# A change to a kernel

A Trainium2 kernel in Tile. Each change is traced through the code before it is run; then its result is given, and at the end why.

## The kernel

This version passes the check below.

~~~python
from contextlib import ExitStack
import concourse.bass as bass
import concourse.tile as tile
from concourse import mybir
from concourse._compat import with_exitstack
from concourse.masks import make_identity
F32 = mybir.dt.float32
I32 = mybir.dt.int32
U32 = mybir.dt.uint32
AF = mybir.ActivationFunctionType
OP = mybir.AluOpType
AX = mybir.AxisListType
PSUM = bass.MemoryType.PSUM
DRAM = bass.MemoryType.DRAM
P = 128
NJ = 8
EG = P * NJ
PAD_DST = 1 << 20
NDEG = 8
EPS = 1e-5
TG = 3
def bcast(ap, n):
    return bass.AP(tensor=ap.tensor, offset=ap.offset, ap=[[0, P], [1, n]])
@with_exitstack
def gnn_moe(ctx, tc, x, src, dst, Ws1, Wn1, gb1, Ws2, Wn2, gb2, Wg, W1, b1, W2, b2, gamma, beta, out):
    nc = tc.nc
    N, D = x.shape
    E = src.shape[0]
    NE = Wg.shape[1]
    C = D // P
    H = W1.shape[2]
    HC = H // P
    NB = (N + P - 1) // P
    G = (E + EG - 1) // EG
    rows = [min(P, N - b * P) for b in range(NB)]
    assert D == 512 and H == 512 and NE == 8 and G <= P
    max_trips = (N - 1) // P
    dram = ctx.enter_context(tc.tile_pool(name="dram", bufs=1, space=DRAM))
    z1 = dram.tile([N, D], F32, name="z1")
    z2 = dram.tile([N, D], F32, name="z2")
    W_AGG1 = D + NDEG
    agg1 = dram.tile([N + P, W_AGG1], F32, name="agg1")
    agg2 = dram.tile([N + P, D], F32, name="agg2")
    consts = ctx.enter_context(tc.tile_pool(name="consts", bufs=1, side="left"))
    ident = consts.tile([P, P], F32, name="ident")
    make_identity(nc, ident)
    iota_row = consts.tile([P, P], F32, name="iota_row")
    nc.gpsimd.iota(iota_row, pattern=[[1, P]], base=0, channel_multiplier=0,
                   allow_small_or_imprecise_dtypes=True)
    iota_p = consts.tile([P, 1], F32, name="iota_p")
    nc.gpsimd.iota(iota_p, pattern=[[0, 1]], base=0, channel_multiplier=1,
                   allow_small_or_imprecise_dtypes=True)
    ones = consts.tile([P, P], F32, name="ones")
    nc.vector.memset(ones, 1.0)
    eps = consts.tile([P, 1], F32, name="eps")
    nc.vector.memset(eps, EPS)
    cnt = consts.tile([P, NB], F32, name="cnt")
    rcnt = consts.tile([P, NB], F32, name="rcnt")
    g_ctx = ExitStack()
    edges = g_ctx.enter_context(tc.tile_pool(name="edges", bufs=1, side="right"))
    rel = edges.tile([P, G, NJ], F32, name="rel")
    srcT = edges.tile([P, G, NJ], I32, name="srcT")
    base = edges.tile([P, G], F32, name="base")
    rowidx = edges.tile([P, G], I32, name="rowidx")
    woff = edges.tile([P, 1], F32, name="woff")
    trips = edges.tile([1, 1], I32, name="trips")
    def edge_tables():
        with tc.tile_pool(name="prep", bufs=1, side="right") as prep, \
                tc.tile_pool(name="prep_ps", bufs=2, space=PSUM) as pps:
            full = E // EG
            raw = {}
            for name, ap, pad in (("dst", dst, PAD_DST), ("src", src, 0)):
                t = prep.tile([G, EG], I32, name=f"{name}_i")
                if full < G:
                    nc.gpsimd.memset(t, pad)
                nc.sync.dma_start(t[:full], ap[: full * EG].rearrange("(g e) -> g e", e=EG))
                if full < G:
                    rest = E - full * EG
                    nc.sync.dma_start(t[full:G, :rest], ap[full * EG :].rearrange("(g e) -> g e", g=1))
                f = prep.tile([G, EG], F32, name=f"{name}_f")
                nc.vector.tensor_copy(f, t)
                raw[name] = f
            d = raw["dst"]
            lo = prep.tile([G, 1], F32, name="lo")
            nc.vector.tensor_reduce(lo, d, AX.X, OP.min)
            kept = prep.tile([G, EG], F32, name="kept")
            nc.vector.scalar_tensor_tensor(kept, d, float(PAD_DST), d, op0=OP.is_lt, op1=OP.mult)
            span = prep.tile([G, 1], F32, name="span")
            nc.vector.tensor_reduce(span, kept, AX.X, OP.max)
            nc.vector.tensor_sub(span, span, lo)
            diag = prep.tile([G, G], F32, name="diag")
            nc.vector.tensor_scalar(diag, ident[:G, :G], lo, None, op0=OP.mult)
            pb = pps.tile([P, G], F32, name="pb")
            nc.tensor.matmul(pb, ones[:G, :], diag, start=True, stop=True)
            nc.vector.tensor_copy(base, pb)
            nc.vector.tensor_scalar(rowidx, base, iota_p, None, op0=OP.add)
            pw = pps.tile([1, G], F32, name="pw")
            nc.tensor.matmul(pw, span, ident[:G, :G], start=True, stop=True)
            widest = prep.tile([1, 1], F32, name="widest")
            nc.vector.tensor_reduce(widest, pw, AX.X, OP.max)
            widest_i = prep.tile([1, 1], I32, name="widest_i")
            nc.vector.tensor_copy(widest_i, widest)
            nc.vector.tensor_scalar(trips, widest_i, 7, None, op0=OP.logical_shift_right)
            for j in range(NJ):
                s = slice(j * P, (j + 1) * P)
                pd = pps.tile([P, G], F32, name="pd")
                nc.tensor.transpose(pd, d[:, s], ident[:G, :G])
                nc.vector.tensor_sub(rel[:, :, j], pd, base)
                pr = pps.tile([P, G], F32, name="pr")
                nc.tensor.transpose(pr, raw["src"][:, s], ident[:G, :G])
                nc.vector.tensor_copy(srcT[:, :, j], pr)
    edge_tables()
    n_trips = nc.values_load(trips[0:1, 0:1], min_val=0, max_val=max_trips)
    def norm_stats(pool, t, n):
        st = pool.tile([P, 6], F32, name="st")
        nc.vector.bn_stats(st[:n], t)
        mv = pool.tile([P, 2], F32, name="mv")
        nc.vector.bn_aggr(mv[:n], st[:n])
        rs = pool.tile([P, 1], F32, name="rs")
        nc.scalar.activation(rs[:n], mv[:n, 1:2], AF.Sqrt, bias=eps[:n], scale=1.0)
        nc.vector.reciprocal(rs[:n], rs[:n])
        return mv, rs
    def add_tiles(pool, psp, z, src_of, rel_of, count, between=None):
        pa = psp.tile([P, D], F32, name="pa")
        pn = psp.tile([P, NDEG], F32, name="pn") if count else None
        for j in range(NJ):
            rows_j = pool.tile([P, D], F32, name="rows_j", bufs=12)
            nc.gpsimd.indirect_dma_start(
                out=rows_j, out_offset=None, in_=z[:, :],
                in_offset=bass.IndirectOffsetOnAxis(ap=src_of(j), axis=0))
            hot = pool.tile([P, P], F32, name="hot", bufs=6)
            nc.vector.tensor_scalar(hot, iota_row, rel_of(j), None, op0=OP.is_equal)
            nc.tensor.matmul(pa, hot, rows_j, start=(j == 0), stop=(j == NJ - 1))
            if count:
                nc.tensor.matmul(pn, hot, ones[:, :NDEG], start=(j == 0), stop=(j == NJ - 1))
            if j == 3 and between is not None:
                between()
        width = W_AGG1 if count else D
        part = pool.tile([P, width], F32, name="part", bufs=2)
        nc.scalar.copy(part[:, :D], pa)
        if count:
            nc.vector.tensor_copy(part[:, D:], pn)
        return part
    def add_rows(agg, part, idx):
        nc.gpsimd.indirect_dma_start(
            out=agg[:, :], out_offset=bass.IndirectOffsetOnAxis(ap=idx, axis=0),
            in_=part, in_offset=None, compute_op=OP.add)
    def aggregate(z, agg, count, tag):
        with tc.tile_pool(name=f"ag{tag}", bufs=1, side="right") as pool, \
                tc.tile_pool(name=f"agp{tag}", bufs=2, space=PSUM) as psp:
            last = [None]
            def flush():
                if last[0] is not None:
                    g, part = last[0]
                    add_rows(agg, part, rowidx[:, g : g + 1])
                    last[0] = None
            for g in range(G):
                part = add_tiles(pool, psp, z, lambda j: srcT[:, g, j : j + 1],
                                 lambda j: rel[:, g, j : j + 1], count, flush)
                last[0] = (g, part)
            flush()
            nc.vector.memset(woff, 0.0)
            with tc.For_i(0, n_trips):
                nc.vector.tensor_scalar(woff, woff, float(P), None, op0=OP.add)
                with tc.For_i(0, G) as g:
                    rel_w = pool.tile([P, NJ], F32, name="rel_w")
                    nc.vector.tensor_scalar(
                        rel_w, rel[:, bass.ds(g, 1), :].rearrange("p g j -> p (g j)"), woff, None,
                        op0=OP.subtract)
                    src_w = pool.tile([P, NJ], I32, name="src_w")
                    nc.vector.tensor_copy(
                        src_w, srcT[:, bass.ds(g, 1), :].rearrange("p g j -> p (g j)"))
                    at = pool.tile([P, 1], F32, name="at")
                    nc.vector.tensor_scalar(at, base[:, bass.ds(g, 1)], woff, float(N),
                                            op0=OP.add, op1=OP.min)
                    idx_w = pool.tile([P, 1], I32, name="idx_w")
                    nc.vector.tensor_tensor(idx_w, at, iota_p, OP.add)
                    part = add_tiles(pool, psp, z, lambda j: src_w[:, j : j + 1],
                                     lambda j: rel_w[:, j : j + 1], count)
                    add_rows(agg, part, idx_w[:, 0:1])
    l_ctx = ExitStack()
    lay = l_ctx.enter_context(tc.tile_pool(name="lay", bufs=1, side="right"))
    def load_w(w, name):
        t = lay.tile([P, C, D], F32, name=name)
        nc.scalar.dma_start(t, w.rearrange("(c p) f -> p c f", p=P))
        return t
    def load_b(b, name):
        t = lay.tile([P, D], F32, name=name)
        nc.scalar.dma_start(t, bcast(b, D))
        return t
    wn1, ws1 = load_w(Wn1, "wn1"), load_w(Ws1, "ws1")
    bb1 = load_b(gb1, "bb1")
    self1 = [lay.tile([P, D], F32, name=f"self1_{b}") for b in range(NB)]
    zero = lay.tile([P, W_AGG1], F32, name="zero")
    nc.gpsimd.memset(zero, 0.0)
    for b in range(NB):
        nc.scalar.dma_start(agg1[b * P : (b + 1) * P, :], zero)
    left = N + P - NB * P
    nc.scalar.dma_start(agg1[NB * P :, :], zero[:left])
    nc.scalar.dma_start(agg2[N:, :], zero[:, :D])
    def transposed(pool, psp, t, n, func):
        pt = psp.tile([P, C, P], F32, name="pt")
        for c in range(C):
            nc.tensor.transpose(pt[:, c, :n], t[:n, c * P : (c + 1) * P], ident[:n, :n])
        tT = pool.tile([P, C, P], F32, name="tT")
        nc.scalar.activation(tT[:, :, :n], pt[:, :, :n], func)
        return tT
    def project(psp, tT, n, w, name):
        pp = psp.tile([P, D], F32, name=name)
        for c in range(C):
            nc.tensor.matmul(pp[:n], tT[:, c, :n], w[:, c, :], start=(c == 0), stop=(c == C - 1))
        return pp
    def batches():
        b = 0
        while b < NB:
            m = 1
            while m < 4 and b + m < NB and rows[b + m] == P:
                m += 1
            if rows[b] < P:
                m = 1
            yield b, m
            b += m
    with tc.tile_pool(name="l1", bufs=2, side="right") as pool, \
            tc.tile_pool(name="l1p", bufs=2, space=PSUM) as psp:
        for b0, m in batches():
            n = rows[b0]
            r = slice(b0 * P, b0 * P + m * n)
            xt = pool.tile([P, 4, D], F32, name="xt")
            nc.sync.dma_start(xt[:n, :m], x[r].rearrange("(t p) d -> p t d", p=n))
            zt = pool.tile([P, 4, D], F32, name="zt")
            for t in range(m):
                mv, rs = norm_stats(pool, xt[:n, t], n)
                xn = pool.tile([P, D], F32, name="xn")
                nc.vector.tensor_scalar(xn[:n], xt[:n, t], mv[:n, 0:1], rs[:n], op0=OP.subtract, op1=OP.mult)
                tT = transposed(pool, psp, xn, n, AF.Copy)
                pz = project(psp, tT, n, wn1, "pz")
                nc.scalar.copy(zt[:n, t], pz[:n])
                pself = project(psp, tT, n, ws1, "pself")
                nc.vector.tensor_add(self1[b0 + t][:n], pself[:n], bb1[:n])
            nc.sync.dma_start(z1[r].rearrange("(t p) d -> p t d", p=n), zt[:n, :m])
    aggregate(z1, agg1, True, 1)
    with tc.tile_pool(name="l2w", bufs=1, side="right") as l2w, \
            tc.tile_pool(name="l2", bufs=3, side="right") as pool, \
            tc.tile_pool(name="l2p", bufs=2, space=PSUM) as psp:
        lay = l2w
        wn2, ws2 = load_w(Wn2, "wn2"), load_w(Ws2, "ws2")
        bb2 = load_b(gb2, "bb2")
        for b in range(NB):
            n = rows[b]
            r = slice(b * P, b * P + n)
            a = pool.tile([P, W_AGG1], F32, name="a")
            nc.sync.dma_start(a[:n], agg1[r, :])
            nc.vector.tensor_scalar(cnt[:n, b : b + 1], a[:n, D : D + 1], 1.0, None, op0=OP.max)
            nc.vector.reciprocal(rcnt[:n, b : b + 1], cnt[:n, b : b + 1])
            h = pool.tile([P, D], F32, name="h")
            nc.vector.scalar_tensor_tensor(h[:n], a[:n, :D], rcnt[:n, b : b + 1], self1[b][:n],
                                           op0=OP.mult, op1=OP.add)
            tT = transposed(pool, psp, h, n, AF.Relu)
            pz = project(psp, tT, n, wn2, "pz")
            zt = pool.tile([P, D], F32, name="zt")
            nc.scalar.copy(zt[:n], pz[:n])
            nc.sync.dma_start(z2[r], zt[:n])
            pself = project(psp, tT, n, ws2, "pself")
            s = pool.tile([P, D], F32, name="s")
            nc.vector.tensor_add(s[:n], pself[:n], bb2[:n])
            sc = pool.tile([P, D], F32, name="sc")
            nc.scalar.activation(sc[:n], s[:n], AF.Copy, scale=cnt[:n, b : b + 1])
            nc.sync.dma_start(agg2[r], sc[:n])
    l_ctx.close()
    wp = ctx.enter_context(tc.tile_pool(name="wp", bufs=1, side="left"))
    wg = wp.tile([P, C, NE], F32, name="wg")
    nc.sync.dma_start(wg, Wg.rearrange("(c p) e -> p c e", p=P))
    w1 = [wp.tile([P, C, H], F32, name=f"w1_{e}") for e in range(NE)]
    w2 = [wp.tile([P, HC, D], F32, name=f"w2_{e}") for e in range(NE)]
    for e in range(NE):
        nc.sync.dma_start(w1[e], W1[e].rearrange("(c p) h -> p c h", p=P))
        nc.sync.dma_start(w2[e], W2[e].rearrange("(c p) d -> p c d", p=P))
    b2b = wp.tile([P, NE, D], F32, name="b2b")
    nc.sync.dma_start(b2b.rearrange("p e d -> p (e d)"), bcast(b2, NE * D))
    gmb = wp.tile([P, NE, D], F32, name="gmb")
    nc.sync.dma_start(gmb.rearrange("p e d -> p (e d)"), bcast(gamma, NE * D))
    bet = wp.tile([NE, D], F32, name="bet")
    nc.sync.dma_start(bet, beta)
    b1T = wp.tile([P, NE * HC], F32, name="b1T")
    with tc.tile_pool(name="b1s", bufs=1, side="right") as pool, \
            tc.tile_pool(name="b1p", bufs=1, space=PSUM) as psp:
        b1r = pool.tile([NE * HC, P], F32, name="b1r")
        nc.sync.dma_start(b1r, b1.rearrange("e (c p) -> (e c) p", p=P))
        pt = psp.tile([P, NE * HC], F32, name="pt")
        nc.tensor.transpose(pt, b1r, ident[: NE * HC, : NE * HC])
        nc.vector.tensor_copy(b1T, pt)
    aggregate(z2, agg2, False, 2)
    g_ctx.close()
    io = ctx.enter_context(tc.tile_pool(name="io", bufs=2, side="right"))
    sm = ctx.enter_context(tc.tile_pool(name="sm", bufs=2, side="right"))
    ps_t = ctx.enter_context(tc.tile_pool(name="ps_t", bufs=2, space=PSUM))
    ps_s = ctx.enter_context(tc.tile_pool(name="ps_s", bufs=1, space=PSUM))
    ps_h = ctx.enter_context(tc.tile_pool(name="ps_h", bufs=2, space=PSUM))
    ps_y = ctx.enter_context(tc.tile_pool(name="ps_y", bufs=3, space=PSUM))
    def begin(b0, m):
        acc = io.tile([P, TG, D], F32, name="acc")
        xT = io.tile([P, C, TG * P], F32, name="xT")
        gates = sm.tile([P, TG, NE], F32, name="gates")
        for t in range(m):
            b = b0 + t
            n = rows[b]
            r = slice(b * P, b * P + n)
            nc.sync.dma_start(acc[:n, t], x[r])
            a = io.tile([P, D], F32, name="a", bufs=1)
            nc.sync.dma_start(a[:n], agg2[r])
            nc.scalar.activation(a[:n], a[:n], AF.Relu, scale=rcnt[:n, b : b + 1])
            nc.vector.tensor_add(acc[:n, t], acc[:n, t], a[:n])
            mv, rs = norm_stats(sm, acc[:n, t], n)
            xn = io.tile([P, D], F32, name="y", bufs=3)
            nc.vector.tensor_scalar(xn[:n], acc[:n, t], mv[:n, 0:1], rs[:n], op0=OP.subtract, op1=OP.mult)
            pt = ps_t.tile([P, C, P], F32, name="pt")
            for c in range(C):
                nc.tensor.transpose(pt[:, c, :n], xn[:n, c * P : (c + 1) * P], ident[:n, :n])
            nc.scalar.copy(xT[:, :, t * P : t * P + n], pt[:, :, :n])
            pl = ps_s.tile([P, D], F32, name="pl")
            for c in range(C):
                nc.tensor.matmul(pl[:n, :NE], xT[:, c, t * P : t * P + n], wg[:, c, :],
                                 start=(c == 0), stop=(c == C - 1))
            lg = sm.tile([P, NE], F32, name="lg")
            nc.vector.tensor_copy(lg[:n], pl[:n, :NE])
            top = sm.tile([P, 8], F32, name="top")
            nc.vector.max(top[:n], lg[:n])
            ti = sm.tile([P, 8], U32, name="ti")
            nc.vector.max_index(ti[:n], top[:n], lg[:n])
            tf = sm.tile([P, 2], F32, name="tf")
            nc.vector.tensor_copy(tf[:n], ti[:n, 0:2])
            w = sm.tile([P, 4], F32, name="w")
            nc.vector.tensor_sub(w[:n, 0:1], top[:n, 1:2], top[:n, 0:1])
            nc.scalar.activation(w[:n, 1:2], w[:n, 0:1], AF.Exp)
            nc.vector.tensor_scalar(w[:n, 2:3], w[:n, 1:2], 1.0, None, op0=OP.add)
            nc.vector.reciprocal(w[:n, 2:3], w[:n, 2:3])
            nc.vector.tensor_mul(w[:n, 3:4], w[:n, 1:2], w[:n, 2:3])
            second = sm.tile([P, NE], F32, name="second")
            nc.vector.tensor_scalar(gates[:n, t], iota_row[:n, :NE], tf[:n, 0:1], w[:n, 2:3],
                                    op0=OP.is_equal, op1=OP.mult)
            nc.vector.tensor_scalar(second[:n], iota_row[:n, :NE], tf[:n, 1:2], w[:n, 3:4],
                                    op0=OP.is_equal, op1=OP.mult)
            nc.vector.tensor_add(gates[:n, t], gates[:n, t], second[:n])
            pg = ps_t.tile([P, C, P], F32, name="pt")
            nc.tensor.transpose(pg[:NE, 0, :n], gates[:n, t], ident[:n, :n])
            gT = sm.tile([NE, P], F32, name="gT")
            nc.vector.tensor_copy(gT[:, :n], pg[:NE, 0, :n])
            pl2 = ps_s.tile([P, D], F32, name="pl")
            nc.tensor.matmul(pl2[:n], gT[:, :n], bet, start=True, stop=True)
            nc.vector.tensor_add(acc[:n, t], acc[:n, t], pl2[:n])
        return acc, xT, gates
    def expert(e, b0, m, acc, xT, gates):
        ntok = sum(rows[b0 : b0 + m])
        hT = []
        for hc in range(HC):
            ph = ps_h.tile([P, TG * P], F32, name="ph")
            for c in range(C):
                nc.tensor.matmul(ph[:, :ntok], w1[e][:, c, hc * P : (hc + 1) * P], xT[:, c, :ntok],
                                 start=(c == 0), stop=(c == C - 1))
            h = io.tile([P, TG * P], F32, name="h", bufs=6)
            nc.scalar.activation(h[:, :ntok], ph[:, :ntok], AF.Relu,
                                 bias=b1T[:, e * HC + hc : e * HC + hc + 1])
            hT.append(h)
        for t in range(m):
            n = rows[b0 + t]
            py = ps_y.tile([P, D], F32, name="py")
            for hc in range(HC):
                nc.tensor.matmul(py[:n], hT[hc][:, t * P : t * P + n], w2[e][:, hc, :],
                                 start=(hc == 0), stop=(hc == HC - 1))
            y = io.tile([P, D], F32, name="y", bufs=3)
            nc.vector.tensor_add(y[:n], py[:n], b2b[:n, e])
            mv, rs = norm_stats(sm, y[:n], n)
            nc.vector.tensor_mul(rs[:n], rs[:n], gates[:n, t, e : e + 1])
            nc.vector.scalar_tensor_tensor(y[:n], y[:n], mv[:n, 0:1], gmb[:n, e],
                                           op0=OP.subtract, op1=OP.mult)
            nc.vector.scalar_tensor_tensor(acc[:n, t], y[:n], rs[:n], acc[:n, t],
                                           op0=OP.mult, op1=OP.add)
    groups = []
    b = 0
    while b < NB:
        m = min(TG, NB - b)
        groups.append((b, m))
        b += m
    ready = begin(*groups[0])
    for i, (b0, m) in enumerate(groups):
        now = ready
        for e in range(NE):
            expert(e, b0, m, *now)
            if e == NE // 2 and i + 1 < len(groups):
                ready = begin(*groups[i + 1])
        for t in range(m):
            n = rows[b0 + t]
            nc.sync.dma_start(out[(b0 + t) * P : (b0 + t) * P + n], now[0][:n, t])
_INS = ["x", "src", "dst", "L0_gnn_W_self1", "L0_gnn_W_neigh1", "L0_gnn_b1", "L0_gnn_W_self2",
        "L0_gnn_W_neigh2", "L0_gnn_b2", "L0_ffn_Wg", "L0_ffn_W1", "L0_ffn_b1", "L0_ffn_W2",
        "L0_ffn_b2", "L0_ffn_gamma", "L0_ffn_beta"]
def kernel(**inputs):
    import numpy as np
    import concourse.bacc as bacc
    from concourse.bass_utils import run_bass_kernel_spmd
    nc = bacc.Bacc("TRN2", target_bir_lowering=False, num_devices=1)
    arrays, args = {}, []
    for name in _INS:
        a = np.ascontiguousarray(inputs[name])
        arrays[f"in_{name}"] = a
        args.append(nc.dram_tensor(f"in_{name}", a.shape, mybir.dt.from_np(a.dtype), kind="ExternalInput").ap())
    shape = arrays["in_x"].shape
    args.append(nc.dram_tensor("out_0", shape, F32, kind="ExternalOutput").ap())
    with tile.TileContext(nc) as tc:
        gnn_moe(tc, *args)
    r = run_bass_kernel_spmd(nc, [arrays], core_ids=[0])
    return r.results[0]["out_0"]
~~~

## The check

Each version is built for the chip and then run in the instruction-level simulator with its race detector on. The run must end, and the outputs must be finite and agree with the reference within bounds. A version can fail by a data race, a semaphore race, a deadlock, NaN or inf, wrong values, a read of memory that it has not written, or a refusal by the build. The simulator fills memory that was never written with NaN and refuses most reads of bytes that still belong to an earlier tile. Tile gives a tile its slot at its first write; tiles of one tag take their slots in the order in which the code first writes them, while other ready work may be reordered; a deadlock over slots is found when the kernel is built.

## Change 1, to the kernel above

~~~diff
--- before.py
+++ after.py
@@ -18,7 +18,6 @@
 PAD_DST = 1 << 20
 NDEG = 8
 EPS = 1e-5
-TG = 3
 def bcast(ap, n):
     return bass.AP(tensor=ap.tensor, offset=ap.offset, ap=[[0, P], [1, n]])
 @with_exitstack
@@ -267,130 +266,239 @@
             nc.scalar.activation(sc[:n], s[:n], AF.Copy, scale=cnt[:n, b : b + 1])
             nc.sync.dma_start(agg2[r], sc[:n])
     l_ctx.close()
+    KD = C * H
     wp = ctx.enter_context(tc.tile_pool(name="wp", bufs=1, side="left"))
     wg = wp.tile([P, C, NE], F32, name="wg")
     nc.sync.dma_start(wg, Wg.rearrange("(c p) e -> p c e", p=P))
-    w1 = [wp.tile([P, C, H], F32, name=f"w1_{e}") for e in range(NE)]
-    w2 = [wp.tile([P, HC, D], F32, name=f"w2_{e}") for e in range(NE)]
+    w1 = wp.tile([P, NE * KD], F32, name="w1")
+    w2 = wp.tile([P, NE * KD], F32, name="w2")
     for e in range(NE):
-        nc.sync.dma_start(w1[e], W1[e].rearrange("(c p) h -> p c h", p=P))
-        nc.sync.dma_start(w2[e], W2[e].rearrange("(c p) d -> p c d", p=P))
-    b2b = wp.tile([P, NE, D], F32, name="b2b")
-    nc.sync.dma_start(b2b.rearrange("p e d -> p (e d)"), bcast(b2, NE * D))
-    gmb = wp.tile([P, NE, D], F32, name="gmb")
-    nc.sync.dma_start(gmb.rearrange("p e d -> p (e d)"), bcast(gamma, NE * D))
+        s = slice(e * KD, (e + 1) * KD)
+        nc.sync.dma_start(w1[:, s].rearrange("p (c h) -> p c h", c=C), W1[e].rearrange("(c p) h -> p c h", p=P))
+        nc.sync.dma_start(w2[:, s].rearrange("p (c d) -> p c d", c=HC), W2[e].rearrange("(c p) d -> p c d", p=P))
     bet = wp.tile([NE, D], F32, name="bet")
     nc.sync.dma_start(bet, beta)
-    b1T = wp.tile([P, NE * HC], F32, name="b1T")
-    with tc.tile_pool(name="b1s", bufs=1, side="right") as pool, \
-            tc.tile_pool(name="b1p", bufs=1, space=PSUM) as psp:
-        b1r = pool.tile([NE * HC, P], F32, name="b1r")
-        nc.sync.dma_start(b1r, b1.rearrange("e (c p) -> (e c) p", p=P))
-        pt = psp.tile([P, NE * HC], F32, name="pt")
-        nc.tensor.transpose(pt, b1r, ident[: NE * HC, : NE * HC])
-        nc.vector.tensor_copy(b1T, pt)
     aggregate(z2, agg2, False, 2)
     g_ctx.close()
+    R = NB * P + P
+    NT = (2 * N + NE * (P - 1)) // P
+    xs = dram.tile([NE * R, D], F32, name="xs")
+    ys = dram.tile([NE * R, D], F32, name="ys")
+    accs = dram.tile([N, D], F32, name="accs")
+    rt = ctx.enter_context(tc.tile_pool(name="rt", bufs=1, side="left"))
+    slot = rt.tile([P, NB, 2], I32, name="slot")
+    wts = rt.tile([P, NB, 2], F32, name="wts")
+    off = rt.tile([1, NT], I32, name="off")
+    eof = rt.tile([1, NT], I32, name="eof")
+    fill = rt.tile([P, NE], F32, name="fill")
+    first = rt.tile([P, NE], F32, name="first")
+    nc.vector.tensor_scalar(first, iota_row[:, :NE], float(R), None, op0=OP.mult)
+    nc.vector.tensor_copy(fill, first)
+    def free_of(inst, group):
+        tc.declare_no_dep(inst.ins, group=group, reason="distinct rows")
+        tc.add_to_no_dep_group(group, inst.ins)
+    def route(b, pool, psp, tri, zero):
+        n = rows[b]
+        r = slice(b * P, b * P + n)
+        acc = pool.tile([P, D], F32, name="acc")
+        nc.sync.dma_start(acc[:n], x[r])
+        a = pool.tile([P, D], F32, name="a")
+        nc.sync.dma_start(a[:n], agg2[r])
+        nc.scalar.activation(a[:n], a[:n], AF.Relu, scale=rcnt[:n, b : b + 1])
+        nc.vector.tensor_add(acc[:n], acc[:n], a[:n])
+        mv, rs = norm_stats(pool, acc[:n], n)
+        xn = pool.tile([P, D], F32, name="xn")
+        nc.vector.tensor_scalar(xn[:n], acc[:n], mv[:n, 0:1], rs[:n], op0=OP.subtract, op1=OP.mult)
+        pt = psp.tile([P, C, P], F32, name="pt")
+        for c in range(C):
+            nc.tensor.transpose(pt[:, c, :n], xn[:n, c * P : (c + 1) * P], ident[:n, :n])
+        xT = pool.tile([P, C, P], F32, name="xT")
+        nc.scalar.copy(xT[:, :, :n], pt[:, :, :n])
+        pl = psp.tile([P, NE], F32, name="pl")
+        for c in range(C):
+            nc.tensor.matmul(pl[:n], xT[:, c, :n], wg[:, c, :], start=(c == 0), stop=(c == C - 1))
+        lg = pool.tile([P, NE], F32, name="lg")
+        nc.vector.tensor_copy(lg[:n], pl[:n])
+        top = pool.tile([P, 8], F32, name="top")
+        nc.vector.max(top[:n], lg[:n])
+        ti = pool.tile([P, 8], U32, name="ti")
+        nc.vector.max_index(ti[:n], top[:n], lg[:n])
+        tf = pool.tile([P, 2], F32, name="tf")
+        nc.vector.tensor_copy(tf[:n], ti[:n, 0:2])
+        w = pool.tile([P, 2], F32, name="w")
+        nc.vector.tensor_sub(w[:n, 0:1], top[:n, 1:2], top[:n, 0:1])
+        nc.scalar.activation(w[:n, 1:2], w[:n, 0:1], AF.Exp)
+        nc.vector.tensor_scalar(w[:n, 0:1], w[:n, 1:2], 1.0, None, op0=OP.add)
+        nc.vector.reciprocal(wts[:n, b, 0:1], w[:n, 0:1])
+        nc.vector.tensor_mul(wts[:n, b, 1:2], w[:n, 1:2], wts[:n, b, 0:1])
+        eq = pool.tile([P, 2, NE], F32, name="eq")
+        for k in range(2):
+            nc.vector.tensor_scalar(eq[:n, k], iota_row[:n, :NE], tf[:n, k : k + 1], None, op0=OP.is_equal)
+        m = pool.tile([P, NE], F32, name="m")
+        nc.vector.tensor_add(m[:n], eq[:n, 0], eq[:n, 1])
+        pr = psp.tile([P, 2, NE], F32, name="pr")
+        nc.tensor.matmul(pr[:n, 0], tri[:n, :n], m[:n], start=True, stop=True)
+        nc.tensor.matmul(pr[:, 1], ones[:n, :], m[:n], start=True, stop=True)
+        rk = pool.tile([P, NE], F32, name="rk")
+        nc.vector.tensor_add(rk[:n], pr[:n, 0], fill[:n])
+        nc.vector.tensor_add(fill, pr[:, 1], fill)
+        gk = pool.tile([P, 2, NE], F32, name="gk")
+        sl = pool.tile([P, 2], F32, name="sl")
+        for k in range(2):
+            nc.vector.tensor_mul(gk[:n, k], eq[:n, k], rk[:n])
+        nc.vector.tensor_reduce(sl[:n], gk[:n], AX.X, OP.add)
+        nc.vector.tensor_copy(slot[:n, b], sl[:n])
+        for k in range(2):
+            free_of(nc.gpsimd.indirect_dma_start(
+                out=xs[:, :], out_offset=bass.IndirectOffsetOnAxis(ap=slot[:n, b, k : k + 1], axis=0),
+                in_=xn[:n], in_offset=None), "xs")
+        g2 = pool.tile([P, 2, NE], F32, name="g2")
+        for k in range(2):
+            nc.vector.tensor_scalar(g2[:n, k], eq[:n, k], wts[:n, b, k : k + 1], None, op0=OP.mult)
+        gates = pool.tile([P, NE], F32, name="gates")
+        nc.vector.tensor_add(gates[:n], g2[:n, 0], g2[:n, 1])
+        pg = psp.tile([P, C, P], F32, name="pt")
+        nc.tensor.transpose(pg[:NE, 0, :n], gates[:n], ident[:n, :n])
+        gT = pool.tile([NE, P], F32, name="gT")
+        nc.scalar.copy(gT[:, :n], pg[:NE, 0, :n])
+        pb = psp.tile([P, D], F32, name="pb")
+        nc.tensor.matmul(pb[:n], gT[:, :n], bet, start=True, stop=True)
+        nc.vector.tensor_add(acc[:n], acc[:n], pb[:n])
+        nc.sync.dma_start(accs[r], acc[:n])
+    def tile_table(pool):
+        cnt_e = pool.tile([P, NE], F32, name="cnt_e")
+        nc.vector.tensor_sub(cnt_e, fill, first)
+        nc.vector.tensor_scalar(cnt_e, cnt_e, float(P - 1), None, op0=OP.add)
+        nti = pool.tile([P, NE], I32, name="nti")
+        nc.vector.tensor_copy(nti, cnt_e)
+        nc.vector.tensor_scalar(nti, nti, 7, None, op0=OP.logical_shift_right)
+        nt = pool.tile([P, NE], F32, name="nt")
+        nc.vector.tensor_copy(nt, nti)
+        upto = pool.tile([P, NE + 1], F32, name="upto")
+        nc.vector.memset(upto, 0.0)
+        for e in range(NE):
+            nc.vector.tensor_add(upto[:, e + 1 : e + 2], upto[:, e : e + 1], nt[:, e : e + 1])
+        it = pool.tile([1, NT], F32, name="it")
+        nc.gpsimd.iota(it, pattern=[[1, NT]], base=0, channel_multiplier=0,
+                       allow_small_or_imprecise_dtypes=True)
+        offf = pool.tile([1, NT], F32, name="offf")
+        eoff = pool.tile([1, NT], F32, name="eoff")
+        nc.vector.memset(offf, 0.0)
+        nc.vector.memset(eoff, 0.0)
+        lo = pool.tile([1, NT], F32, name="lo")
+        inside = pool.tile([1, NT], F32, name="inside")
+        at = pool.tile([1, NT], F32, name="at")
+        for e in range(NE):
+            nc.vector.tensor_scalar(lo, it, upto[0:1, e : e + 1], None, op0=OP.is_ge)
+            nc.vector.scalar_tensor_tensor(inside, it, upto[0:1, e + 1 : e + 2], lo,
+                                           op0=OP.is_lt, op1=OP.mult)
+            nc.vector.tensor_scalar(at, it, upto[0:1, e : e + 1], float(P), op0=OP.subtract, op1=OP.mult)
+            nc.vector.tensor_scalar(at, at, float(e * R), None, op0=OP.add)
+            nc.vector.tensor_mul(at, at, inside)
+            nc.vector.tensor_add(offf, offf, at)
+            nc.vector.scalar_tensor_tensor(eoff, inside, float(e), eoff, op0=OP.mult, op1=OP.add)
+        nc.vector.tensor_copy(off, offf)
+        nc.vector.tensor_copy(eof, eoff)
+    with tc.tile_pool(name="rc", bufs=1, side="right") as rc, \
+            tc.tile_pool(name="r", bufs=2, side="right") as pool, \
+            tc.tile_pool(name="rp", bufs=2, space=PSUM) as psp:
+        tri = rc.tile([P, P], F32, name="tri")
+        nc.vector.tensor_scalar(tri, iota_row, iota_p, None, op0=OP.is_gt)
+        zero = rc.tile([P, D], F32, name="zero")
+        nc.gpsimd.memset(zero, 0.0)
+        for b in range(NB):
+            route(b, pool, psp, tri, zero)
+        ends = rc.tile([P, NE], I32, name="ends")
+        nc.vector.tensor_scalar(ends, fill, iota_p, None, op0=OP.add)
+        for e in range(NE):
+            free_of(nc.gpsimd.indirect_dma_start(
+                out=xs[:, :], out_offset=bass.IndirectOffsetOnAxis(ap=ends[:, e : e + 1], axis=0),
+                in_=zero, in_offset=None), "xs")
+        tile_table(rc)
     io = ctx.enter_context(tc.tile_pool(name="io", bufs=2, side="right"))
-    sm = ctx.enter_context(tc.tile_pool(name="sm", bufs=2, side="right"))
-    ps_t = ctx.enter_context(tc.tile_pool(name="ps_t", bufs=2, space=PSUM))
-    ps_s = ctx.enter_context(tc.tile_pool(name="ps_s", bufs=1, space=PSUM))
-    ps_h = ctx.enter_context(tc.tile_pool(name="ps_h", bufs=2, space=PSUM))
-    ps_y = ctx.enter_context(tc.tile_pool(name="ps_y", bufs=3, space=PSUM))
-    def begin(b0, m):
-        acc = io.tile([P, TG, D], F32, name="acc")
-        xT = io.tile([P, C, TG * P], F32, name="xT")
-        gates = sm.tile([P, TG, NE], F32, name="gates")
-        for t in range(m):
-            b = b0 + t
+    eb_ctx = ExitStack()
+    eb = eb_ctx.enter_context(tc.tile_pool(name="eb", bufs=1, side="left"))
+    ep_ctx = ExitStack()
+    ps_t = ep_ctx.enter_context(tc.tile_pool(name="ps_t", bufs=1, space=PSUM))
+    ps_m = ep_ctx.enter_context(tc.tile_pool(name="ps_m", bufs=2, space=PSUM))
+    b1b = eb.tile([P, NE * H], F32, name="b1b")
+    nc.scalar.dma_start(b1b, bcast(b1, NE * H))
+    b2b = eb.tile([P, NE * D], F32, name="b2b")
+    nc.scalar.dma_start(b2b, bcast(b2, NE * D))
+    gmb = eb.tile([P, NE * D], F32, name="gmb")
+    nc.scalar.dma_start(gmb, bcast(gamma, NE * D))
+    def turned(src, name, func):
+        pt = ps_t.tile([P, C, P], F32, name=f"p{name}")
+        for c in range(C):
+            nc.tensor.transpose(pt[:, c], src[:, c * P : (c + 1) * P], ident)
+        t = io.tile([P, C, P], F32, name=name)
+        nc.scalar.activation(t, pt, func)
+        return t
+    def times(lhs, w, e, name):
+        pm = ps_m.tile([P, D], F32, name=name)
+        for c in range(C):
+            nc.tensor.matmul(pm, lhs[:, c], w[:, bass.ds(e * KD + c * D, D)],
+                             start=(c == 0), stop=(c == C - 1))
+        return pm
+    def read(tile, i, engines, most):
+        insts, values = nc.values_load_multi_w_load_instructions(
+            tile[0:1, i : i + 1], engines=engines, min_val=0, max_val=most,
+            skip_runtime_bounds_check_because="tile_table makes them from counts, within these bounds")
+        for inst in insts:
+            tc.keep_in_program_order(inst)
+        return values[0]
+    def fetch(i):
+        o = read(off, i, [mybir.EngineType.SP], NE * R - P)
+        xg = io.tile([P, D], F32, name="xg", bufs=4)
+        nc.sync.dma_start(xg, xs[bass.ds(o, P), :])
+        return o, xg
+    def turn_x(i, o, xg):
+        e = read(eof, i, [mybir.EngineType.PE, mybir.EngineType.DVE], NE - 1)
+        return o, e, turned(xg, "xT", AF.Copy)
+    def up(o, e, xT):
+        ph = times(xT, w1, e, "ph")
+        h = io.tile([P, H], F32, name="h")
+        nc.vector.tensor_add(h, ph, b1b[:, bass.ds(e * H, H)])
+        return o, e, h
+    def turn_h(o, e, h):
+        return o, e, turned(h, "hT", AF.Relu)
+    def down(o, e, hT):
+        py = times(hT, w2, e, "py")
+        y = io.tile([P, D], F32, name="y")
+        nc.vector.tensor_add(y, py, b2b[:, bass.ds(e * D, D)])
+        mv, rs = norm_stats(io, y, P)
+        nc.vector.scalar_tensor_tensor(y, y, mv[:, 0:1], gmb[:, bass.ds(e * D, D)],
+                                       op0=OP.subtract, op1=OP.mult)
+        nc.scalar.activation(y, y, AF.Copy, scale=rs)
+        free_of(nc.sync.dma_start(ys[bass.ds(o, P), :], y), "ys")
+    state = {}
+    for s in range(-4, NT):
+        if 0 <= s + 1 < NT:
+            state[s + 1] = up(*state[s + 1])
+        if s >= 0:
+            state[s] = turn_h(*state[s])
+        if 0 <= s + 2 < NT:
+            state[s + 2] = turn_x(s + 2, *state[s + 2])
+        if s + 4 < NT:
+            state[s + 4] = fetch(s + 4)
+        if s >= 0:
+            down(*state.pop(s))
+    ep_ctx.close()
+    eb_ctx.close()
+    with tc.tile_pool(name="fin", bufs=3, side="right") as pool:
+        for b in range(NB):
             n = rows[b]
             r = slice(b * P, b * P + n)
-            nc.sync.dma_start(acc[:n, t], x[r])
-            a = io.tile([P, D], F32, name="a", bufs=1)
-            nc.sync.dma_start(a[:n], agg2[r])
-            nc.scalar.activation(a[:n], a[:n], AF.Relu, scale=rcnt[:n, b : b + 1])
-            nc.vector.tensor_add(acc[:n, t], acc[:n, t], a[:n])
-            mv, rs = norm_stats(sm, acc[:n, t], n)
-            xn = io.tile([P, D], F32, name="y", bufs=3)
-            nc.vector.tensor_scalar(xn[:n], acc[:n, t], mv[:n, 0:1], rs[:n], op0=OP.subtract, op1=OP.mult)
-            pt = ps_t.tile([P, C, P], F32, name="pt")
-            for c in range(C):
-                nc.tensor.transpose(pt[:, c, :n], xn[:n, c * P : (c + 1) * P], ident[:n, :n])
-            nc.scalar.copy(xT[:, :, t * P : t * P + n], pt[:, :, :n])
-            pl = ps_s.tile([P, D], F32, name="pl")
-            for c in range(C):
-                nc.tensor.matmul(pl[:n, :NE], xT[:, c, t * P : t * P + n], wg[:, c, :],
-                                 start=(c == 0), stop=(c == C - 1))
-            lg = sm.tile([P, NE], F32, name="lg")
-            nc.vector.tensor_copy(lg[:n], pl[:n, :NE])
-            top = sm.tile([P, 8], F32, name="top")
-            nc.vector.max(top[:n], lg[:n])
-            ti = sm.tile([P, 8], U32, name="ti")
-            nc.vector.max_index(ti[:n], top[:n], lg[:n])
-            tf = sm.tile([P, 2], F32, name="tf")
-            nc.vector.tensor_copy(tf[:n], ti[:n, 0:2])
-            w = sm.tile([P, 4], F32, name="w")
-            nc.vector.tensor_sub(w[:n, 0:1], top[:n, 1:2], top[:n, 0:1])
-            nc.scalar.activation(w[:n, 1:2], w[:n, 0:1], AF.Exp)
-            nc.vector.tensor_scalar(w[:n, 2:3], w[:n, 1:2], 1.0, None, op0=OP.add)
-            nc.vector.reciprocal(w[:n, 2:3], w[:n, 2:3])
-            nc.vector.tensor_mul(w[:n, 3:4], w[:n, 1:2], w[:n, 2:3])
-            second = sm.tile([P, NE], F32, name="second")
-            nc.vector.tensor_scalar(gates[:n, t], iota_row[:n, :NE], tf[:n, 0:1], w[:n, 2:3],
-                                    op0=OP.is_equal, op1=OP.mult)
-            nc.vector.tensor_scalar(second[:n], iota_row[:n, :NE], tf[:n, 1:2], w[:n, 3:4],
-                                    op0=OP.is_equal, op1=OP.mult)
-            nc.vector.tensor_add(gates[:n, t], gates[:n, t], second[:n])
-            pg = ps_t.tile([P, C, P], F32, name="pt")
-            nc.tensor.transpose(pg[:NE, 0, :n], gates[:n, t], ident[:n, :n])
-            gT = sm.tile([NE, P], F32, name="gT")
-            nc.vector.tensor_copy(gT[:, :n], pg[:NE, 0, :n])
-            pl2 = ps_s.tile([P, D], F32, name="pl")
-            nc.tensor.matmul(pl2[:n], gT[:, :n], bet, start=True, stop=True)
-            nc.vector.tensor_add(acc[:n, t], acc[:n, t], pl2[:n])
-        return acc, xT, gates
-    def expert(e, b0, m, acc, xT, gates):
-        ntok = sum(rows[b0 : b0 + m])
-        hT = []
-        for hc in range(HC):
-            ph = ps_h.tile([P, TG * P], F32, name="ph")
-            for c in range(C):
-                nc.tensor.matmul(ph[:, :ntok], w1[e][:, c, hc * P : (hc + 1) * P], xT[:, c, :ntok],
-                                 start=(c == 0), stop=(c == C - 1))
-            h = io.tile([P, TG * P], F32, name="h", bufs=6)
-            nc.scalar.activation(h[:, :ntok], ph[:, :ntok], AF.Relu,
-                                 bias=b1T[:, e * HC + hc : e * HC + hc + 1])
-            hT.append(h)
-        for t in range(m):
-            n = rows[b0 + t]
-            py = ps_y.tile([P, D], F32, name="py")
-            for hc in range(HC):
-                nc.tensor.matmul(py[:n], hT[hc][:, t * P : t * P + n], w2[e][:, hc, :],
-                                 start=(hc == 0), stop=(hc == HC - 1))
-            y = io.tile([P, D], F32, name="y", bufs=3)
-            nc.vector.tensor_add(y[:n], py[:n], b2b[:n, e])
-            mv, rs = norm_stats(sm, y[:n], n)
-            nc.vector.tensor_mul(rs[:n], rs[:n], gates[:n, t, e : e + 1])
-            nc.vector.scalar_tensor_tensor(y[:n], y[:n], mv[:n, 0:1], gmb[:n, e],
-                                           op0=OP.subtract, op1=OP.mult)
-            nc.vector.scalar_tensor_tensor(acc[:n, t], y[:n], rs[:n], acc[:n, t],
-                                           op0=OP.mult, op1=OP.add)
-    groups = []
-    b = 0
-    while b < NB:
-        m = min(TG, NB - b)
-        groups.append((b, m))
-        b += m
-    ready = begin(*groups[0])
-    for i, (b0, m) in enumerate(groups):
-        now = ready
-        for e in range(NE):
-            expert(e, b0, m, *now)
-            if e == NE // 2 and i + 1 < len(groups):
-                ready = begin(*groups[i + 1])
-        for t in range(m):
-            n = rows[b0 + t]
-            nc.sync.dma_start(out[(b0 + t) * P : (b0 + t) * P + n], now[0][:n, t])
+            acc = pool.tile([P, D], F32, name="acc")
+            nc.sync.dma_start(acc[:n], accs[r])
+            for k in range(2):
+                yk = pool.tile([P, D], F32, name=f"yk{k}")
+                nc.gpsimd.indirect_dma_start(
+                    out=yk[:n], out_offset=None, in_=ys[:, :],
+                    in_offset=bass.IndirectOffsetOnAxis(ap=slot[:n, b, k : k + 1], axis=0))
+                nc.vector.scalar_tensor_tensor(acc[:n], yk[:n], wts[:n, b, k : k + 1], acc[:n],
+                                               op0=OP.mult, op1=OP.add)
+            nc.sync.dma_start(out[r], acc[:n])
 _INS = ["x", "src", "dst", "L0_gnn_W_self1", "L0_gnn_W_neigh1", "L0_gnn_b1", "L0_gnn_W_self2",
         "L0_gnn_W_neigh2", "L0_gnn_b2", "L0_ffn_Wg", "L0_ffn_W1", "L0_ffn_b1", "L0_ffn_W2",
         "L0_ffn_b2", "L0_ffn_gamma", "L0_ffn_beta"]
~~~

### Trace

1. Hunks, in order.
- `TG` is removed.
- `w1`, `w2` become flat `[P, NE*KD]` tiles, `KD` = 2048. `b2b`, `gmb`, `b1T` and pools `b1s`, `b1p` leave this place.
- New DRAM tiles `xs`, `ys` (`NE*R` rows) and `accs`. New pool `rt`: `slot`, `wts`, `off`, `eof`, `fill`, `first`. `free_of` declares DMAs independent within a group.
- `route`: top-2 gating, ranks, scatter of `xn` into `xs`, store to `accs`. PSUM tags `pt`, `pl`, `pr`, `pb`.
- `tile_table` fills `off` and `eof` for `NT` tiles. Zero rows are scattered at `ends`.
- Pools `io`, `eb` (`b1b`, `b2b`, `gmb`), `ps_t`, `ps_m`. A pipeline over `s` uses register offsets `o`, `e` and stores to `ys`.
- `begin`, `expert` and the group loop go. Pool `fin` gathers from `ys` and writes `out`.

2. Removed blocks. `b1s`/`b1p` fed only `b1T`, which has no reader left. `out` was ordered behind `acc`; in `fin` it is again stored from an `acc` tile written by the last `scalar_tensor_tensor`. No explicit wait is lost.

3. PSUM banks. `rp` has four tags × 2 = 8 banks; `pt` is 4×128×4 = 2048 B, one bank, and `pg` shares its tag. The expert phase has `pxT`, `phT` × 1 and `ph`, `py` × 2 = 6. Both fit in 8.

4. SBUF in the expert phase, bytes per partition.
- `wp`: 128 + 65536 + 65536 + 2048 = 133248. `eb`: 3×16384 = 49152.
- `io`: `xg` 8192, `xT`/`h`/`hT`/`y` 4×4096, `st`/`mv`/`rs` 192, giving 24768.
- `consts`: 1600 plus 8·NB. `rt`: 16·NB + 8·NT + 64, about 32·NB + 120.
- Sum: 208768 + 40·NB + about 120, against about 208 KiB = 212992. The margin of about 4,000 holds up to NB near 100.
- `self1` alone takes 2 KiB per block in the first phase, so NB stays below that. `fin` needs 18432 B after `eb` has closed. Space closes.

5. Do the two `start=True` matmuls into `pr` spoil each other? The Trainium skill, "PSUM — Partial Sum Buffer", states that such a matmul clears bits over the bank, not data. Each is a one-matmul group, so `pr[:n, 0]` keeps its values when `pr[:, 1]` is written. Each DVE reader takes one PSUM input.

6. Ranks. `tri[k, m]` = (m > k), so `pr[m, 0]` counts earlier rows that chose each expert. `fill` starts at e·R and is read by `rk` before `tensor_add(fill, pr[:, 1], fill)`. If block 0 sends 30 rows to expert 2, they take 2R..2R+29 and block 1 starts at 2R+30. Slots are unique, and 8R is far below 2^24. `ends` covers e·R+cnt .. +127, at most e·R + NB·P + 127, inside R. Token rows and zero rows are disjoint, so "distinct rows" is true for `xs`.

7. Who writes the rows `fetch` reads? Expert e has ceil(cnt/128) tiles ending below cnt+128, covered by tokens and zero rows. Row range 0..127 is always written, even with cnt = 0. Zero rows give finite `y` because `eps` is in the `Sqrt` bias. `fin` gathers only `slot` rows, all inside stored tiles. How the builder orders a reader behind a group of independent writers is not printed.

8. Pipeline by hand. s=-4, -3: fetch 0, 1. s=-2: `turn_x(0)`, fetch 2. s=-1: `up(0)`, `turn_x(1)`, fetch 3. s=0: `up(1)`, `turn_h(0)`, `turn_x(2)`, fetch 4, `down(0)`. At a middle s, `xg(s+4)` takes the slot of `xg(s)`, read two steps earlier. `xT(s+2)` takes the slot of `xT(s)`, consumed at s-1. `h(s+1)` and `h(s)` fill two slots. At s=NT-1 only `turn_h` and `down` run. Tuples match the signatures, and no slot waits on a later write.

9. New operands. `o` is loaded on SP and used only by `nc.sync` DMAs. `e` is loaded on PE and DVE, where `times`, `b1b`, `b2b`, `gmb` use it; the ScalarE instructions use neither. `e*KD + c*D` ends at 7·2048 + 1536 + 512 = 16384, the row length. On a register offset in a matmul's moving operand, the Trainium skill does not say. The arithmetic is relu(x·W1 + b1), then (y − mean)·gamma·rs, weighted by `wts`, with gates·beta already in `accs`: the same sum as before.

10. What do tiles beyond the real count hold? `NT = (2 * N + NE * (P - 1)) // P` is the worst case. The real count is (2N + pad)/128, pad being the eight round-ups, each 0..127. N is not printed; with N = 2048, NT = 5112 // 128 = 39. Counts of 500, 530, 490, 520, 515, 505, 526, 510 give 4+5+4+5+5+4+5+4 = 36 tiles. For i = 36, 37, 38, `inside` is 0 for every e, so `offf` and `eoff` keep their `memset` 0. All NT tiles run without a guard, so these three have o = 0, e = 0.

11. Their stores. Each runs `free_of(nc.sync.dma_start(ys[bass.ds(o, P), :], y), "ys")` onto `ys[0:128]`, the rows tile 0 also wrote. Is anything ordering them?
- `y` has two slots, so `tensor_add(y, py, ...)` of tile i+2 waits for the store of tile i to finish. That chain orders tile 0 before 36, and 36 before 38.
- Tiles 36 and 37 use different `y` slots, as do 37 and 38. The write-after-write edge on `ys` is the one `declare_no_dep` drops.
- The SP neighbours between them are the register loads and `xg` fetches, and these stop at s = NT-5, so the last stores follow each other directly.
- The Trainium skill, "DMA: Bandwidth & Descriptors", warns that a later descriptor may finish writing before an earlier one and that sharing a queue does not order two DMAs; only a wait on the completion semaphore does.
- Two adjacent spare tiles therefore write the same DRAM bytes with no order. The bytes are identical, so `out` would be right, but the accesses race.

12. How sure is it that two spares exist? Spares number about (1016 − pad)/128, rounded down. An average pad near 508 gives three or four. One or none needs pad above roughly 760, which is unlikely for eight counts.

13. Weighing. Space, banks, slots, indices and values close in steps 3 to 9. The register-offset matmul and the ordering of readers behind the independent groups rest on unprinted builder behaviour and are not counted. The one fault shown by the printed lines is the unordered pair of stores to `ys[0:128]` at the end of the expert loop, present on every schedule once two spare tiles exist. The forecast is a data race on `ys`; a pass would need fewer than two spares or a detector that lets the declared independence stand.

Verdict before the run: it fails with a data race (chance of passing: 30 in 100).

### Result

The version failed with a data race.

~~~text
RaceCondition: Single-core race (core 0)
WRITE(ys_16648) without proper synchronization with prior op WRITE(ys_16648) that updates DMAHW1_49 to 1232, but this WRITE only waited on DMAHW1_49 >= 1216. Both are SDMA packets (numbered per (queue, engine) ring, over the whole run, in the order their producers registered them): prior is packets on HWDGE queue of SP (qSPDynamicHW) engines 0,1,2,3,4,5,6,7,8,9,10,11,12,13,14,15 (#549 on engine 0); current is packets on HWDGE queue of SP (qSPDynamicHW) engines 0,1,2,3,4,5,6,7,8,9,10,11,12,13,14,15 (#550 on engine 0): same ring (engine 0), but no packet from #549 up to (not including) #550 carr [cut]
Prior Instruction I-25458 :  SP DMACopy wait:S[Activation_49]>=1151 out=[dt.float32@ys_16648_set:R[SP_tmp_38362][[512, 128], [1, 512]], R64[SP_bcreg1_lo:SP_bcreg1_hi]] in=[dt.float32@y_25447_set:[[512, 128], [1, 512]], R64[SP_bcreg1_lo:SP_bcreg1_hi]] queue=qSPDynamicHW mode=Copy oob_is_err=True cce_op=AluOpType.bypass single_packet=False ant_dge_precooked=True  update:S[DMAHW1_49]+=16
Current Instruction I-25489 :  SP DMACopy wait:S[Activation_49]>=1155 out=[dt.float32@ys_16648_set:R[SP_tmp_38408][[512, 128], [1, 512]], R64[SP_bcreg1_lo:SP_bcreg1_hi]] in=[dt.float32@y_25478_set:[[512, 128], [1, 512]], R64[SP_bcreg1_lo:SP_bcreg1_hi]] queue=qSPDynamicHW mode=Copy oob_is_err=True cce_op=AluOpType.bypass single_packet=False ant_dge_precooked=True  update:S[DMAHW2_49]+=16
~~~

## Trying a fix

Step 11 found this fault: I-25458 and I-25489 are `ys` stores with adjacent ring packets #549 and #550, and the second waited only for DMAHW1_49 >= 1216, not 1232. Spare tiles share o = 0, so `"distinct rows"` is false for `"ys"`. Dropping that declaration restores ordering without another offset table.

~~~diff
--- before.py
+++ after.py
@@ -471,5 +471,5 @@
                                        op0=OP.subtract, op1=OP.mult)
         nc.scalar.activation(y, y, AF.Copy, scale=rs)
-        free_of(nc.sync.dma_start(ys[bass.ds(o, P), :], y), "ys")
+        nc.sync.dma_start(ys[bass.ds(o, P), :], y)
     state = {}
     for s in range(-4, NT):
~~~

Without the declaration, Tile should see register-offset stores into one DRAM tile as possibly overlapping and make each wait for the previous one's completion, spares included. The waits follow program order, so no cycle appears, and slots, banks and SBUF totals stay the same. The `xs` group keeps its declaration because its rows are unique. The remaining risk is a fault in `fin`, which runs after the reported race; its gathers should wait for the ordered stores. Chance of passing: 87 in 100.

The patched version passed the check.

The run confirms that ordering the `ys` stores is enough, and that no second fault showed in `fin`; the patched version was not run on a chip. The patch cures the fault but likely adds more order than needed: real tiles write distinct rows, yet their stores lose the declared independence too, and with it a possible overlap. The `"xs"` declaration is true and needs no mending.

## Why change 1 failed

The rule comes from the Trainium skill, "DMA: Bandwidth & Descriptors": a shared queue does not order two DMAs' writes; only a wait on the completion semaphore does. Before the change there was no `ys`: expert results were summed in the SBUF tile `acc`, and `out` was stored to static, disjoint rows.

By the code, spare tiles compute identical bytes from the same `xs` rows and expert 0, so only the checker objects (not run on a chip).

The trace in hindsight. Steps 10 and 11 decided it, and both hold: spare tiles keep `o` = 0, and adjacent ones sit in different `y` slots with the `ys` edge declared away.

Step 10's example rested on a guessed N = 2048 and invented counts, step 12 on a likely padding; the message shows two stores overlapping on `ys` and adjacent in the ring, which needs at least two spares; one spare would overlap only tile 0, and the `y` slots order those two. It also settles step 13's doubt: the detector does not accept the declared independence. Steps 7 and 9 rested on unprinted builder behaviour. The patched version keeps the register-offset matmul and the `"xs"` group with its readers in `fetch`, and it passed, which settles both doubts for the simulator only. For readers behind a `"ys"` group it settles nothing, as that group is gone. The trace named no second fault, and the run showed none.

To carry over. Where DMA writes at data-computed offsets are declared independent and the loop runs a worst-case tile count, work out the offset the spare trips get. A shared default such as 0 makes their writes overlap, and one queue does not order them.
